# A change to a kernel

A Trainium2 kernel in Tile for eight cores. Each change is traced through the code before it is run; then its result is given, and at the end why.

## The inputs

From the reference program:

~~~python
kernel_name = 'mk_macaron_d1_jaxref_r8_3c3bdf'
~~~

The reference program's inputs, by name, type and shape, before any split over the cores:

~~~text
L0_attn_x: bfloat16 [1, 1024, 256]
L0_attn_Wq: bfloat16 [256, 256]
L0_attn_bq: bfloat16 [256]
L0_attn_Wk: bfloat16 [256, 64]
L0_attn_bk: bfloat16 [64]
L0_attn_Wv: bfloat16 [256, 64]
L0_attn_bv: bfloat16 [64]
L0_attn_Wo: bfloat16 [256, 256]
L0_attn_bo: bfloat16 [256]
L0_ffn_gate_w: bfloat16 [16, 256]
L0_ffn_sgate_w: bfloat16 [1, 256]
L0_ffn_w13: bfloat16 [16, 352, 256]
L0_ffn_w2: bfloat16 [16, 256, 176]
L0_ffn_shared_gate_up_w: bfloat16 [1408, 256]
L0_ffn_shared_down_w: bfloat16 [256, 704]
~~~

## The kernel

This version passes the check below.

~~~python
import numpy as np
import concourse.bass as bass
from concourse import mybir
from concourse.kernels.custom_comms.mesh import (
    tile_mesh_allgather_device,
    tile_mesh_alltoall_device,
)
F32, BF, I32 = mybir.dt.float32, mybir.dt.bfloat16, mybir.dt.int32
AF, ALU, AX = mybir.ActivationFunctionType, mybir.AluOpType, mybir.AxisListType
GROUPS = [list(range(8))]
CORES = ("core_a", "core_b", "hbm")
EPS = 1e-5
NI = 440
KI = 110
def input_shard_spec():
    return {
        "L0_ffn_w13": (CORES, None, None),
        "L0_ffn_w2": (CORES, None, None),
        "L0_ffn_shared_down_w": (None, CORES),
    }
def _core_table():
    tab = np.zeros((8, 128, 80), np.float32)
    p = np.arange(128)
    upper = p >= 64
    ab = (p % 32) // 16
    inv = 1.0 / 10000.0 ** (np.arange(0, 8, 2, dtype=np.float32) / 8)
    for c in range(8):
        pos = np.where(upper, 64 * (15 - c) + p - 64, 64 * c + p).astype(np.float32)
        f = np.outer(pos, inv.astype(np.float32))
        tab[c, :, 0:8] = np.repeat(np.cos(f), 2, axis=1)
        s = np.repeat(np.sin(f), 2, axis=1)
        s[:, 0::2] *= -1
        tab[c, :, 8:16] = s
        for i in range(1, 8):
            m = float(c + i < 8)
            k = i - 1
            tab[c, :, 16 + k] = np.where(ab == 0, 1 - m, m)
            tab[c, :, 23 + k] = np.where(ab == 1, m, 0)
            tab[c, :, 30 + k] = np.where(ab == 1, 1 - m, 0)
            tab[c, :, 37 + k] = m
            tab[c, :, 44 + k] = np.where(upper, 1 - m, 0)
            tab[c, :, 51 + k] = np.where(upper, 0, 1 - m)
            tab[c, :, 58 + k] = np.where(upper, 1, m)
            tab[c, :, 65 + k] = np.where(upper, 0, 1 - m)
        tab[c, :, 72] = ab == 0
        tab[c, :, 73] = ab == 1
    return tab
def _static_table():
    t = np.zeros((128, 392), np.float32)
    p = np.arange(128)
    t[:, 0:128] = np.eye(128)
    q = np.arange(64)
    t[:, 128:192] = (p[:, None] % 64) == q[None]
    t[:, 192:256] = np.where(p[:, None] < 64, 1.0, (p[:, None] - 64) <= q[None])
    t[:, 256:320] = np.where(p[:, None] < 64, p[:, None] <= q[None], 0.0)
    for ab in range(2):
        for j in range(4):
            for d in range(9):
                t[32 * j + 16 * (1 - ab) + d, 320 + 36 * ab + 9 * j + d] = 1.0
    return t
def kernel(tc, ins, outs):
    nc = tc.nc
    import ml_dtypes
    ins = {k: v.ap() if hasattr(v, "ap") and callable(v.ap) else v[:] for k, v in ins.items()}
    core_tab = nc.inline_tensor(_core_table(), name="core_tab")
    stat_tab = nc.inline_tensor(_static_table().astype(ml_dtypes.bfloat16), name="stat_tab")
    x_in = ins["L0_attn_x"][0]
    out = outs[0][0]
    mm, tr = nc.tensor.matmul, nc.tensor.transpose
    act, V = nc.scalar.activation, nc.vector
    from contextlib import ExitStack
    with ExitStack() as es:
        cp = es.enter_context(tc.sbuf_pool(name="consts", bufs=1))
        wk = es.enter_context(tc.sbuf_pool(name="work", bufs=3))
        stat = cp.tile([128, 392], BF, name="stat")
        xin = cp.tile([128, 8, 256], BF, name="xin")
        w13n = cp.tile([88, 8, 256], BF, name="w13n")
        shn = cp.tile([88, 2, 256], BF, name="shn")
        w2n = cp.tile([128, 2, NI], BF, name="w2n")
        gn = cp.tile([19, 256], BF, name="gn")
        tab = cp.tile([128, 80], F32, name="tab")
        xown = cp.tile([128, 256], BF, name="xown")
        wqkv = cp.tile([128, 2, 704], BF, name="wqkv")
        bqkv = cp.tile([1, 704], BF, name="bqkv")
        wo = cp.tile([128, 2, 256], BF, name="wo")
        bo = cp.tile([1, 256], BF, name="bo")
        ones = cp.tile([1, 128], BF, name="ones")
        ET = mybir.EngineType
        w13 = ins["L0_ffn_w13"].flatten_outer_dims()
        w2 = ins["L0_ffn_w2"]
        shw = ins["L0_ffn_shared_gate_up_w"]
        xA = x_in[0:512].rearrange("(r p) h -> p r h", p=64)
        xB = x_in[512:1024].rearrange("(r p) h -> p r h", p=64)[:, ::-1]
        ld = tc.manual_schedule(engines={ET.SP, ET.PE, ET.Activation, ET.DVE})
        es.enter_context(ld)
        nc.sync.dma_start(out=xin[0:64, 0:4], in_=xA[:, 0:4])
        nc.scalar.dma_start(out=xin[64:128, 0:4], in_=xB[:, 0:4])
        nc.sync.dma_start(out=stat[:], in_=stat_tab[:])
        nc.scalar.dma_start(out=w13n[:], in_=w13.rearrange("(q p) h -> p q h", p=88))
        nc.sync.dma_start(out=xin[0:64, 4:8], in_=xA[:, 4:8])
        nc.scalar.dma_start(out=xin[64:128, 4:8], in_=xB[:, 4:8])
        nc.sync.dma_start(out=gn[0:16], in_=ins["L0_ffn_gate_w"][:])
        nc.sync.dma_start(out=gn[18:19], in_=ins["L0_ffn_sgate_w"][:])
        for e in range(2):
            nc.sync.dma_start(
                out=w2n[:, :, e * 176 : (e + 1) * 176],
                in_=w2[e].rearrange("(k p) i -> p k i", p=128),
            )
        nc.sync.dma_start(
            out=w2n[:, :, 352:440],
            in_=ins["L0_ffn_shared_down_w"].rearrange("(k p) i -> p k i", p=128),
        )
        pid = nc.gpsimd.partition_id()
        nc.gpsimd.dma_start(out=gn[16:18], in_=ins["L0_ffn_gate_w"][bass.ds(pid * 2, 2)])
        nc.gpsimd.dma_start(out=shn[:], in_=shw.rearrange("(t r) h -> r t h", t=2)[bass.ds(pid * 88, 88)])
        nc.gpsimd.dma_start(out=tab[:], in_=core_tab[bass.ds(pid, 1)].rearrange("o p f -> (o p) f"))
        nc.gpsimd.dma_start(out=xown[0:64], in_=x_in[bass.ds(pid * 64, 64)])
        nc.gpsimd.dma_start(out=xown[64:128], in_=x_in[bass.ds(960 - pid * 64, 64)])
        nc.sync.dma_start(out=wqkv[:, :, 192:448], in_=ins["L0_attn_Wq"].rearrange("(k p) n -> p k n", p=128))
        nc.sync.dma_start(out=wqkv[:, :, 0:64], in_=ins["L0_attn_Wk"].rearrange("(k p) n -> p k n", p=128))
        nc.sync.dma_start(out=wqkv[:, :, 64:128], in_=ins["L0_attn_Wv"].rearrange("(k p) n -> p k n", p=128))
        nc.sync.dma_start(out=bqkv[:, 192:448], in_=ins["L0_attn_bq"].unsqueeze(0))
        nc.sync.dma_start(out=bqkv[:, 0:64], in_=ins["L0_attn_bk"].unsqueeze(0))
        nc.sync.dma_start(out=bqkv[:, 64:128], in_=ins["L0_attn_bv"].unsqueeze(0))
        nc.sync.dma_start(out=wo[:], in_=ins["L0_attn_Wo"].rearrange("(k p) n -> p k n", p=128))
        nc.sync.dma_start(out=bo[:], in_=ins["L0_attn_bo"].unsqueeze(0))
        for o in range(2):
            for dst, a, n in ((128, 0, 64), (448, 192, 256)):
                nc.gpsimd.tensor_copy(
                    wqkv[:, :, dst + o : dst + n : 2], wqkv[:, :, a + 1 - o : a + n : 2]
                )
                nc.gpsimd.tensor_copy(bqkv[:, dst + o : dst + n : 2], bqkv[:, a + 1 - o : a + n : 2])
        ident = stat[:, 0:128]
        istack = stat[:, 128:192]
        zer = cp.tile([128, 512], BF, name="zer")
        V.memset(zer[:], 0.0)
        V.memset(ones[:], 1.0)
        epsb = cp.tile([128, 1], F32, name="epsb")
        V.memset(epsb[:], EPS)
        w2T = cp.tile([128, 4, 256], BF, name="w2T")
        V.memset(w2T[96:128], 0.0)
        qpad = cp.tile([128, 8, 4, 2, 2, 8], BF, name="qpad")
        V.memset(qpad[:], 0.0)
        vst = cp.tile([128, 9, 8, 32], BF, name="vst")
        V.memset(vst[:], 0.0)
        WT = cp.tile([128, 2, 2 * NI], BF, name="WT")
        gT = cp.tile([128, 2, 19], BF, name="gT")
        WTall = cp.tile([128, 8, 2, 2 * NI], BF, name="WTall")
        w2Tall = cp.tile([128, 8, 4, 256], BF, name="w2Tall")
        xnT = cp.tile([128, 8, 2, 128], BF, name="xnT")
        part = cp.tile([128, 8, 256], BF, name="part")
        got = cp.tile([128, 8, 256], BF, name="got")
        LNEXP = lambda: nc.scalar.preload_act_table_set("natural_log_exp_and_others")
        SILU = lambda: nc.scalar.preload_act_table_set("silu_and_others")
        def rsqrt(var, dst, n):
            l = wk.tile([128, n], F32, tag="l%d" % n, name="l")
            act(l[:], var, AF.Ln, bias=epsb[:])
            act(dst, l[:], AF.Exp, scale=-0.5)
        def router(lg, n, own, coef_e, coef_s):
            ne = own[1] - own[0]
            ncol = max(16, own[1])
            top = wk.tile([128, n, 8], F32, tag="top", name="top")
            ls = wk.tile([128, n, 18], F32, tag="ls", name="ls")
            th = wk.tile([128, n, 19], F32, tag="th", name="th")
            for t in range(n):
                V.max(top[:, t], lg[:, t, 0:16])
            act(th[:, :, 18:19], lg[:, :, ncol : ncol + 1], AF.Tanh, scale=0.5)
            V.tensor_tensor(
                ls[:, :, 0:ncol], lg[:, :, 0:ncol], top[:, :, 0:1].to_broadcast([128, n, ncol]), ALU.subtract
            )
            act(th[:, :, 0:ncol], ls[:, :, 0:ncol], AF.Tanh, scale=0.5)
            mk = wk.tile([128, n, ne], F32, tag="mk", name="mk")
            V.tensor_tensor(
                mk[:], lg[:, :, own[0] : own[1]], top[:, :, 3:4].to_broadcast([128, n, ne]), ALU.is_ge
            )
            V.tensor_scalar(coef_s, th[:, :, 18:19], 0.25, 0.25, ALU.mult, ALU.add)
            dn = wk.tile([128, n, 18], F32, tag="dn", name="dn")
            V.tensor_scalar(dn[:, :, 0:ncol], th[:, :, 0:ncol], -1.0, 1.0, ALU.mult, ALU.add)
            rc = wk.tile([128, n, 18], F32, tag="rc", name="rc")
            V.reciprocal(rc[:, :, 0:ncol], dn[:, :, 0:ncol])
            ex = wk.tile([128, n, 18], F32, tag="ex", name="ex")
            V.scalar_tensor_tensor(
                ex[:, :, 0:ncol], th[:, :, 0:ncol], 1.0, rc[:, :, 0:ncol], ALU.add, ALU.mult
            )
            sm = wk.tile([128, n, 1], F32, tag="sm", name="sm")
            V.tensor_reduce(sm[:], ex[:, :, 0:16], AX.X, ALU.add)
            V.scalar_tensor_tensor(mk[:], ex[:, :, own[0] : own[1]], 0.5, mk[:], ALU.mult, ALU.mult)
            rs = wk.tile([128, n, 1], F32, tag="rs", name="rs")
            V.reciprocal(rs[:], sm[:])
            V.tensor_tensor(coef_e, mk[:], rs[:].to_broadcast([128, n, ne]), ALU.mult)
        def ffn_gu(ps, xT, wt):
            g = ps.tile([128, NI], F32, tag="g", name="g", bufs=2)
            u = ps.tile([128, NI], F32, tag="u", name="u", bufs=2)
            for k in range(2):
                mm(g[:], lhsT=xT[k], rhs=wt[:, k, 0:NI], start=k == 0, stop=k == 1)
            for k in range(2):
                mm(u[:], lhsT=xT[k], rhs=wt[:, k, NI : 2 * NI], start=k == 0, stop=k == 1)
            sg = wk.tile([128, NI], BF, tag="sg", name="sg")
            act(sg[:], g[:], AF.Silu)
            return sg, u
        def ffn_tr(ps, gu, coefs):
            sg, u = gu
            h = wk.tile([128, NI], BF, tag="h", name="h")
            for (a, b), cf in zip(((0, 176), (176, 352), (352, 440)), coefs):
                V.scalar_tensor_tensor(h[:, a:b], sg[:, a:b], cf, u[:, a:b], ALU.mult, ALU.mult)
            hp = ps.tile([128, 4, 128], BF, tag="hp", name="hp", bufs=2)
            for k in range(4):
                tr(hp[0:KI, k], h[:, k * KI : (k + 1) * KI], ident)
            hT = wk.tile([KI, 4, 128], BF, tag="hT", name="hT")
            nc.scalar.copy(hT[:], hp[0:KI])
            return hT
        def ffn_down(hT, w2t, out_ps, start, stop):
            for k in range(4):
                mm(out_ps, lhsT=hT[:, k], rhs=w2t[0:KI, k], start=start and k == 0, stop=stop and k == 3)
        def ffn(ps, n, xT, wt, w2t, coefs, out_ps, start, stop, done, first=None):
            gus, hTs = {}, {}
            gus[0] = ffn_gu(ps, xT(0), wt(0))
            for t in range(n + 1):
                if t + 1 < n:
                    gus[t + 1] = ffn_gu(ps, xT(t + 1), wt(t + 1))
                if t == 0 and first:
                    first()
                if t >= 1:
                    o = out_ps(t - 1)
                    ffn_down(hTs.pop(t - 1), w2t(t - 1), o, start(t - 1), stop(t - 1))
                if t < n:
                    hTs[t] = ffn_tr(ps, gus.pop(t), coefs(t))
                if t >= 1:
                    done(t - 1, o)
        with tc.psum_pool(name="psA", bufs=1) as ps:
            LNEXP()
            mv = cp.tile([128, 8, 2], F32, name="mv")
            rstd = cp.tile([128, 8], F32, name="rstd")
            lg = ps.tile([128, 8, 19], F32, tag="lg", name="lg", bufs=1)
            wrm = ps.tile([128, 512], F32, tag="g", name="wrm", bufs=2)
            for i in range(9):
                mm(wrm[:], lhsT=zer[:, 0:128], rhs=zer[:], start=True, stop=True)
            coef = cp.tile([128, 8, 3], F32, name="coef")
            def ln_stats(b):
                for t in range(4 * b, 4 * b + 4):
                    st = wk.tile([128, 6], F32, tag="st", name="st")
                    V.bn_stats(st[:], xin[:, t])
                    V.bn_aggr(mv[:, t], st[:])
                rsqrt(mv[:, 4 * b : 4 * b + 4, 1], rstd[:, 4 * b : 4 * b + 4], 4)
            def ln_norm(t):
                xn = wk.tile([128, 256], BF, tag="xn", name="xn", bufs=8)
                V.tensor_scalar(xn[:], xin[:, t], mv[:, t, 0:1], rstd[:, t : t + 1], ALU.subtract, ALU.mult)
                return xn
            def ln_tr(t, xn):
                xp = ps.tile([128, 2, 128], BF, tag="hp", name="xp", bufs=2)
                for k in range(2):
                    tr(xp[:, k], xn[:, k * 128 : (k + 1) * 128], ident)
                nc.scalar.copy(xnT[:, t], xp[:])
            def logits(t):
                for k in range(2):
                    mm(lg[:, t], lhsT=xnT[:, t, k], rhs=gT[:, k], start=k == 0, stop=k == 1)
            blocks = [w13n[:, 0], w13n[:, 1], w13n[:, 4], w13n[:, 5], shn[:, 0]]
            blocks += [w13n[:, 2], w13n[:, 3], w13n[:, 6], w13n[:, 7], shn[:, 1]]
            ln_stats(0)
            xns = [ln_norm(t) for t in range(4)]
            gp = ps.tile([128, 2, 20], BF, tag="hp", name="gp", bufs=2)
            for k in range(2):
                tr(gp[:, k, 0:19], gn[:, k * 128 : (k + 1) * 128], ident[0:19, 0:19])
            nc.scalar.copy(gT[:], gp[:, :, 0:19])
            ln_stats(1)
            for k in range(2):
                wp = ps.tile([128, 2 * NI], BF, tag="u", name="wp", bufs=2)
                for i, blk in enumerate(blocks):
                    tr(wp[:, i * 88 : (i + 1) * 88], blk[:, k * 128 : (k + 1) * 128], ident[0:88, 0:88])
                nc.scalar.copy(WT[:, k], wp[:])
            SILU()
            for t in range(4):
                ln_tr(t, xns[t])
                if t:
                    logits(t - 1)
            logits(3)
            router(lg[:, 0:4], 4, (16, 18), coef[:, 0:4, 0:2], coef[:, 0:4, 2:3])
            tile_mesh_allgather_device(tc, WTall[:], WT[:], "R p k f -> S p R k f", replica_groups=GROUPS)
            def second_half():
                w2p = ps.tile([KI, 4, 256], BF, tag="out", name="w2p", bufs=1)
                for hh in range(2):
                    for k in range(4):
                        tr(w2p[:, k, hh * 128 : (hh + 1) * 128], w2n[:, hh, k * KI : (k + 1) * KI], ident)
                V.tensor_copy(w2T[0:KI], w2p[:])
                xns = [ln_norm(t) for t in range(4, 8)]
                for t in range(4, 8):
                    ln_tr(t, xns[t - 4])
                    if t > 4:
                        logits(t - 1)
                logits(7)
                router(lg[:, 4:8], 4, (16, 18), coef[:, 4:8, 0:2], coef[:, 4:8, 2:3])
            def part_out(t, o):
                V.tensor_copy(part[:, t], o)
            ffn(
                ps, 8, lambda t: [xnT[:, t, k] for k in range(2)], lambda t: WT, lambda t: w2T,
                lambda t: [coef[:, t, i : i + 1] for i in range(3)],
                lambda t: ps.tile([128, 256], F32, tag="out", name="op", bufs=1)[:],
                lambda t: True, lambda t: True, part_out, second_half,
            )
            tile_mesh_alltoall_device(tc, got[:], part[:], replica_groups=GROUPS)
            LNEXP()
            V.memset(vst[:, 0, :, 8], 1.0)
            V.memset(vst[:, 8, :, 24], 1.0)
            for i in range(1, 8):
                V.tensor_copy(vst[:, i, :, 8], tab[:, 57 + i : 58 + i].to_broadcast([128, 8]))
                V.tensor_copy(vst[:, i, :, 24], tab[:, 64 + i : 65 + i].to_broadcast([128, 8]))
        def layernorm(x, dst, nm):
            st = wk.tile([128, 6], F32, tag="st", name="st")
            V.bn_stats(st[:], x)
            m = cp.tile([128, 2], F32, name=nm + "mv")
            V.bn_aggr(m[:], st[:])
            l = cp.tile([128, 1], F32, name=nm + "l")
            rsqrt(m[:, 1:2], l[:], 1)
            V.tensor_scalar(dst, x, m[:, 0:1], l[:], ALU.subtract, ALU.mult)
        x1 = cp.tile([128, 256], F32, name="x1")
        x2 = cp.tile([128, 256], F32, name="x2")
        kvs = cp.tile([128, 256], BF, name="kvs")
        kva = cp.tile([128, 8 * 256], BF, name="kva")
        onT = cp.tile([128, 2, 128], BF, name="onT")
        with tc.psum_pool(name="psB", bufs=1) as ps:
            rs = ps.tile([128, 256], F32, tag="misc", name="rs", bufs=2)
            for r in range(8):
                mm(rs[:], lhsT=ident, rhs=got[:, r], start=r == 0, stop=r == 7)
            V.tensor_tensor(x1[:], xown[:], rs[:], ALU.add)
            xn2 = cp.tile([128, 256], BF, name="xn2")
            layernorm(x1[:], xn2[:], "n2")
            xp = ps.tile([128, 2, 128], BF, tag="misc", name="xp", bufs=2)
            for k in range(2):
                tr(xp[:, k], xn2[:, k * 128 : (k + 1) * 128], ident)
            xT2 = cp.tile([128, 2, 128], BF, name="xT2")
            nc.scalar.copy(xT2[:], xp[:])
            xTaa = cp.tile([128, 2, 2, 64], BF, name="xTaa")
            V.tensor_copy(xTaa[:], xp[:, :, 0:64].unsqueeze(2).to_broadcast([128, 2, 2, 64]))
            kvq = ps.tile([128, 2, 512], F32, tag="S", name="kvq", bufs=3)
            kv, qq = kvq[:, 0], kvq[:, 1]
            for a, b, lt, dst in (
                (0, 192, None, kv[:, 0:192]),
                (64, 128, xTaa, kv[:, 192:256]),
                (192, 704, None, qq),
            ):
                for k in range(2):
                    l = xT2[:, k] if lt is None else xTaa[:, k].rearrange("p a b -> p (a b)")
                    mm(dst, lhsT=l, rhs=wqkv[:, k, a:b], start=k == 0, stop=False)
                mm(dst, lhsT=ones[:], rhs=bqkv[:, a:b], start=False, stop=True)
            cos, sin = tab[:, 0:8], tab[:, 8:16]
            def rope(x, xr, n, nm):
                t1 = cp.tile([128, n, 8], F32, name=nm + "1")
                t2 = cp.tile([128, n, 8], F32, name=nm + "2")
                for t, v, w in ((t1, x, cos), (t2, xr, sin)):
                    V.tensor_tensor(
                        t[:], v.rearrange("p (n d) -> p n d", d=8), w.unsqueeze(1).to_broadcast([128, n, 8]), ALU.mult
                    )
                return t1, t2
            nc.scalar.copy(kvs[:, 128:192], kv[:, 64:128])
            nc.scalar.copy(kvs[:, 192:256], kv[:, 192:256])
            k1, k2 = rope(kv[:, 0:64], kv[:, 128:192], 8, "kr")
            kpad = cp.tile([128, 4, 2, 16], BF, name="kpad")
            k1v = k1[:].rearrange("p (j s) d -> p j (s d)", j=4).unsqueeze(2).to_broadcast([128, 4, 2, 16])
            k2v = k2[:].rearrange("p (j s) d -> p j (s d)", j=4).unsqueeze(2).to_broadcast([128, 4, 2, 16])
            V.tensor_tensor(kpad[:], k1v, k2v, ALU.add)
            ktp = ps.tile([128, 128], BF, tag="misc", name="ktp", bufs=2)
            tr(ktp[:], kpad[:].rearrange("p j a x -> p (j a x)"), ident)
            nc.scalar.copy(kvs[:, 0:128], ktp[:])
            tile_mesh_allgather_device(
                tc, kva[:].rearrange("p (r f) -> p r f", r=8), kvs[:], "R p f -> S p R f", replica_groups=GROUPS
            )
            q1, q2 = rope(qq[:, 0:256], qq[:, 256:512], 32, "qr")
            q1v = q1[:].rearrange("p (j s h) d -> p j s h d", j=4, s=2)
            q2v = q2[:].rearrange("p (j s h) d -> p j s h d", j=4, s=2)
            for s in range(2):
                for ab in range(2):
                    P = slice(64 * ab, 64 * ab + 64)
                    dst = qpad[P, s * 4 : s * 4 + 4, :, ab, s, :].rearrange("p h j d -> p j h d")
                    V.tensor_tensor(dst, q1v[P, :, s], q2v[P, :, s], ALU.add)
            kd1 = cp.tile([128, 128], BF, name="kd1")
            kd2 = cp.tile([128, 64], BF, name="kd2")
            V.tensor_scalar(kd1[:], kvs[:, 0:128], tab[:, 73:74], None, ALU.mult)
            V.tensor_scalar(kd2[:], kvs[:, 0:64], tab[:, 72:73], None, ALU.mult)
            qmp = ps.tile([128, 512], F32, tag="misc", name="qmp", bufs=2)
            for sh in range(8):
                mm(qmp[:, sh * 64 : (sh + 1) * 64], lhsT=qpad[:, sh].rearrange("p j a s d -> p (j a s d)"), rhs=istack, start=True, stop=True)
            qm = cp.tile([128, 512], BF, name="qm")
            nc.scalar.copy(qm[:, 0:256], qmp[:, 0:256])
            V.tensor_copy(qm[:, 256:512], qmp[:, 256:512])
            vab = kvs[:, 128:192].rearrange("p (g d) -> p g d", g=8)
            V.tensor_copy(vst[:, 0, :, 0:8], vab)
            V.tensor_copy(vst[0:64, 8, :, 16:24], vab[0:64])
            acc = ps.tile([128, 512], F32, tag="misc", name="acc", bufs=2)
            scale = float(1.0 / np.sqrt(8.0))
            vpid = nc.vector.partition_id()
            order = [0, 8] + list(range(1, 8))
            def prep(i):
                if i == 0:
                    return kd1
                if i == 8:
                    return kd2
                off = V.snap(((vpid + i) % 8) * 256)
                kst = wk.tile([128, 128], BF, tag="kst", name="kst")
                t3 = wk.tile([128, 64], BF, tag="t3", name="t3")
                ka = kva[:, bass.ds(off, 64)]
                kb = kva[:, bass.ds(off + 64, 64)]
                V.tensor_scalar(kst[:, 0:64], ka, tab[:, 15 + i : 16 + i], None, ALU.mult)
                V.tensor_scalar(t3[:], kb, tab[:, 22 + i : 23 + i], None, ALU.mult)
                V.scalar_tensor_tensor(kst[:, 64:128], ka, tab[:, 29 + i : 30 + i], t3[:], ALU.mult, ALU.add)
                v1 = kva[:, bass.ds(off + 128, 64)].rearrange("p (g d) -> p g d", g=8)
                v2 = kva[:, bass.ds(off + 192, 64)].rearrange("p (g d) -> p g d", g=8)
                t4 = wk.tile([128, 8, 8], BF, tag="t4", name="t4")
                V.tensor_scalar(t4[:], v1, tab[:, 36 + i : 37 + i], None, ALU.mult)
                V.scalar_tensor_tensor(vst[:, i, :, 0:8], v2, tab[:, 43 + i : 44 + i], t4[:], ALU.mult, ALU.add)
                V.tensor_scalar(vst[:, i, :, 16:24], v1, tab[:, 50 + i : 51 + i], None, ALU.mult)
                return kst
            def scores(i, kst):
                K = 64 if i == 8 else 128
                P_ = wk.tile([128, 4, 512], BF, tag="P", name="P")
                for jj in range(2):
                    S = ps.tile([128, 2, 512], F32, tag="S", name="S", bufs=3)
                    for x in range(2):
                        j = jj * 2 + x
                        R = slice(32 * j, 32 * j + 32)
                        mm(S[0:K, x], lhsT=kst[R, 0:K], rhs=qm[R], start=True, stop=True)
                    act(P_[0:K, 2 * jj : 2 * jj + 2], S[0:K], AF.Exp, scale=scale)
                    if i in (0, 8):
                        msk = stat[0:K, 192:256] if i == 0 else stat[0:K, 256:320]
                        pv = P_[0:K, 2 * jj : 2 * jj + 2].rearrange("p j (x q) -> p (j x) q", q=64)
                        V.tensor_tensor(pv, pv, msk.unsqueeze(1).to_broadcast([K, 16, 64]), ALU.mult)
                return P_
            def values(n, i, P_):
                K = 64 if i == 8 else 128
                for s in range(2):
                    for j in range(4):
                        mm(
                            acc[32 * j : 32 * j + 32, s * 256 : (s + 1) * 256],
                            lhsT=vst[0:K, i, 2 * j + s], rhs=P_[0:K, j, s * 256 : (s + 1) * 256],
                            start=(n == 0 and s == 0), stop=(n == 8), skip_group_check=True,
                        )
            prev = None
            for n, i in enumerate(order):
                cur = (n, i, scores(i, prep(i)))
                if prev:
                    values(*prev)
                prev = cur
            values(*prev)
            oT = cp.tile([128, 512], BF, name="oT")
            nc.scalar.copy(oT[:, 0:256], acc[:, 0:256])
            V.tensor_copy(oT[:, 256:512], acc[:, 256:512])
            ot = ps.tile([128, 8, 4, 9], F32, tag="S", name="ot", bufs=3)
            for sh in range(8):
                for ab in range(2):
                    mm(
                        ot[64 * ab : 64 * ab + 64, sh].rearrange("p j d -> p (j d)"),
                        lhsT=oT[:, sh * 64 : (sh + 1) * 64], rhs=stat[:, 320 + 36 * ab : 356 + 36 * ab],
                        start=True, stop=True, skip_group_check=True,
                    )
            rz = cp.tile([128, 8, 4, 1], F32, name="rz")
            V.reciprocal(rz[:], ot[:, :, :, 8:9])
            on = cp.tile([128, 4, 2, 4, 8], BF, name="on")
            for s in range(2):
                V.tensor_tensor(
                    on[:, :, s].rearrange("p j h d -> p h j d"), ot[:, s * 4 : s * 4 + 4, :, 0:8],
                    rz[:, s * 4 : s * 4 + 4].to_broadcast([128, 4, 4, 8]), ALU.mult,
                )
            onf = on[:].rearrange("p j s h d -> p (j s h d)")
            op = ps.tile([128, 2, 128], BF, tag="misc", name="onp", bufs=2)
            for k in range(2):
                tr(op[:, k], onf[:, k * 128 : (k + 1) * 128], ident)
            V.tensor_copy(onT[:, 0], op[:, 0])
            nc.scalar.copy(onT[:, 1], op[:, 1])
            tile_mesh_allgather_device(tc, w2Tall[:], w2T[:], "R p k f -> S p R k f", replica_groups=GROUPS)
        with tc.psum_pool(name="psC", bufs=1) as ps:
            yo = ps.tile([128, 256], F32, tag="out", name="yo", bufs=1)
            for k in range(2):
                mm(yo[:], lhsT=onT[:, k], rhs=wo[:, k], start=k == 0, stop=False)
            mm(yo[:], lhsT=ones[:], rhs=bo[:], start=False, stop=True)
            V.tensor_tensor(x2[:], x1[:], yo[:], ALU.add)
            xn3 = cp.tile([128, 256], BF, name="xn3")
            layernorm(x2[:], xn3[:], "n3")
            SILU()
            xp = ps.tile([128, 2, 128], BF, tag="hp", name="xp", bufs=2)
            for k in range(2):
                tr(xp[:, k], xn3[:, k * 128 : (k + 1) * 128], ident)
            xT3 = cp.tile([128, 2, 128], BF, name="xT3")
            V.tensor_copy(xT3[:], xp[:])
            g17 = cp.tile([128, 2, 17], BF, name="g17")
            nc.gpsimd.tensor_copy(g17[:, :, 0:16], gT[:, :, 0:16])
            nc.gpsimd.tensor_copy(g17[:, :, 16:17], gT[:, :, 18:19])
            lg = ps.tile([128, 1, 17], F32, tag="lg", name="lg2", bufs=1)
            for k in range(2):
                mm(lg[:, 0], lhsT=xT3[:, k], rhs=g17[:, k], start=k == 0, stop=k == 1)
            coef2 = cp.tile([128, 1, 17], F32, name="coef2")
            router(lg, 1, (0, 16), coef2[:, :, 0:16], coef2[:, :, 16:17])
            yp = ps.tile([128, 256], F32, tag="out", name="yp", bufs=1)
            ffn(
                ps, 8, lambda r: [xT3[:, k] for k in range(2)], lambda r: WTall[:, r], lambda r: w2Tall[:, r],
                lambda r: [coef2[:, 0, 2 * r : 2 * r + 1], coef2[:, 0, 2 * r + 1 : 2 * r + 2], coef2[:, 0, 16:17]],
                lambda r: yp[:], lambda r: r == 0, lambda r: r == 7, lambda r, o: None,
            )
            yb = cp.tile([128, 256], BF, name="yb")
            V.tensor_tensor(yb[:], x2[:], yp[:], ALU.add)
            ya = cp.tile([128, 8, 256], BF, name="ya")
            tile_mesh_allgather_device(tc, ya[:], yb[:], "R p f -> S p R f", replica_groups=GROUPS)
            nc.sync.dma_start(out=out[0:512].rearrange("(r p) h -> p r h", p=64), in_=ya[0:64])
            nc.scalar.dma_start(out=out[512:1024].rearrange("(r p) h -> p r h", p=64)[:, ::-1], in_=ya[64:128])
~~~

## The check

Each version is built for the chip and then run in the instruction-level simulator with its race detector on. The run must end, and the outputs must be finite and agree with the reference within bounds. A version can fail by a data race, a semaphore race, a deadlock, NaN or inf, wrong values, a read of memory that it has not written, or a refusal by the build. The simulator fills memory that was never written with NaN and refuses most reads of bytes that still belong to an earlier tile. Tile gives a tile its slot at its first write; tiles of one tag take their slots in the order in which the code first writes them, while other ready work may be reordered; a deadlock over slots is found when the kernel is built.

## Change 1, to the kernel above

~~~diff
--- before.py
+++ after.py
@@ -95,10 +95,10 @@
         es.enter_context(ld)
         nc.sync.dma_start(out=xin[0:64, 0:4], in_=xA[:, 0:4])
         nc.scalar.dma_start(out=xin[64:128, 0:4], in_=xB[:, 0:4])
+        nc.sync.dma_start(out=xin[0:64, 4:8], in_=xA[:, 4:8])
         nc.sync.dma_start(out=stat[:], in_=stat_tab[:])
+        nc.scalar.dma_start(out=xin[64:128, 4:8], in_=xB[:, 4:8])
         nc.scalar.dma_start(out=w13n[:], in_=w13.rearrange("(q p) h -> p q h", p=88))
-        nc.sync.dma_start(out=xin[0:64, 4:8], in_=xA[:, 4:8])
-        nc.scalar.dma_start(out=xin[64:128, 4:8], in_=xB[:, 4:8])
         nc.sync.dma_start(out=gn[0:16], in_=ins["L0_ffn_gate_w"][:])
         nc.sync.dma_start(out=gn[18:19], in_=ins["L0_ffn_sgate_w"][:])
         for e in range(2):
@@ -165,6 +165,7 @@
             for t in range(n):
                 V.max(top[:, t], lg[:, t, 0:16])
             act(th[:, :, 18:19], lg[:, :, ncol : ncol + 1], AF.Tanh, scale=0.5)
+            yield
             V.tensor_tensor(
                 ls[:, :, 0:ncol], lg[:, :, 0:ncol], top[:, :, 0:1].to_broadcast([128, n, ncol]), ALU.subtract
             )
@@ -174,20 +175,50 @@
                 mk[:], lg[:, :, own[0] : own[1]], top[:, :, 3:4].to_broadcast([128, n, ne]), ALU.is_ge
             )
             V.tensor_scalar(coef_s, th[:, :, 18:19], 0.25, 0.25, ALU.mult, ALU.add)
+            yield
             dn = wk.tile([128, n, 18], F32, tag="dn", name="dn")
             V.tensor_scalar(dn[:, :, 0:ncol], th[:, :, 0:ncol], -1.0, 1.0, ALU.mult, ALU.add)
+            yield
             rc = wk.tile([128, n, 18], F32, tag="rc", name="rc")
             V.reciprocal(rc[:, :, 0:ncol], dn[:, :, 0:ncol])
+            yield
             ex = wk.tile([128, n, 18], F32, tag="ex", name="ex")
             V.scalar_tensor_tensor(
                 ex[:, :, 0:ncol], th[:, :, 0:ncol], 1.0, rc[:, :, 0:ncol], ALU.add, ALU.mult
             )
+            yield
             sm = wk.tile([128, n, 1], F32, tag="sm", name="sm")
             V.tensor_reduce(sm[:], ex[:, :, 0:16], AX.X, ALU.add)
             V.scalar_tensor_tensor(mk[:], ex[:, :, own[0] : own[1]], 0.5, mk[:], ALU.mult, ALU.mult)
             rs = wk.tile([128, n, 1], F32, tag="rs", name="rs")
             V.reciprocal(rs[:], sm[:])
             V.tensor_tensor(coef_e, mk[:], rs[:].to_broadcast([128, n, ne]), ALU.mult)
+        def newton(var, dst, n):
+            s0 = 0.5 ** (4.0 / 9.0)
+            s1 = -2.0 * s0**3
+            ve = wk.tile([128, n], F32, tag="ve", name="ve")
+            V.tensor_scalar(ve[:], var, EPS, None, ALU.add)
+            yield
+            z = wk.tile([128, n], F32, tag="z", name="z")[:]
+            V.tensor_scalar(z.bitcast(I32), ve[:].bitcast(I32), -0.5, 1593760480.0, ALU.mult, ALU.add)
+            yield
+            for s in (s0, s1):
+                t = wk.tile([128, n], F32, tag="nt", name="t")
+                V.tensor_tensor(t[:], z, ve[:], ALU.mult)
+                yield
+                V.tensor_tensor(t[:], t[:], z, ALU.mult)
+                yield
+                z2 = dst if s == s1 else wk.tile([128, n], F32, tag="zz", name="zz")[:]
+                V.scalar_tensor_tensor(z2, t[:], 3.0 * s * s, z, ALU.subtract, ALU.mult)
+                yield
+                z = z2
+        def weave(steps, fill=()):
+            fill = list(fill)
+            for _ in steps:
+                if fill:
+                    fill.pop(0)()
+            for f in fill:
+                f()
         def ffn_gu(ps, xT, wt):
             g = ps.tile([128, NI], F32, tag="g", name="g", bufs=2)
             u = ps.tile([128, NI], F32, tag="u", name="u", bufs=2)
@@ -228,69 +259,81 @@
                 if t >= 1:
                     done(t - 1, o)
         with tc.psum_pool(name="psA", bufs=1) as ps:
-            LNEXP()
+            SILU()
             mv = cp.tile([128, 8, 2], F32, name="mv")
             rstd = cp.tile([128, 8], F32, name="rstd")
             lg = ps.tile([128, 8, 19], F32, tag="lg", name="lg", bufs=1)
             wrm = ps.tile([128, 512], F32, tag="g", name="wrm", bufs=2)
-            for i in range(9):
-                mm(wrm[:], lhsT=zer[:, 0:128], rhs=zer[:], start=True, stop=True)
+            def warm(n, w=512):
+                for i in range(n):
+                    mm(wrm[:, 0:w], lhsT=zer[:, 0:128], rhs=zer[:, 0:w], start=True, stop=True)
+            warm(9)
             coef = cp.tile([128, 8, 3], F32, name="coef")
-            def ln_stats(b):
-                for t in range(4 * b, 4 * b + 4):
-                    st = wk.tile([128, 6], F32, tag="st", name="st")
-                    V.bn_stats(st[:], xin[:, t])
-                    V.bn_aggr(mv[:, t], st[:])
-                rsqrt(mv[:, 4 * b : 4 * b + 4, 1], rstd[:, 4 * b : 4 * b + 4], 4)
-            def ln_norm(t):
-                xn = wk.tile([128, 256], BF, tag="xn", name="xn", bufs=8)
-                V.tensor_scalar(xn[:], xin[:, t], mv[:, t, 0:1], rstd[:, t : t + 1], ALU.subtract, ALU.mult)
-                return xn
-            def ln_tr(t, xn):
+            sts, xns = {}, {}
+            def stats(t):
+                sts[t] = wk.tile([128, 6], F32, tag="st", name="st", bufs=8)
+                V.bn_stats(sts[t][:], xin[:, t])
+            def norm(t):
+                xns[t] = wk.tile([128, 256], BF, tag="xn", name="xn", bufs=8)
+                V.tensor_scalar(xns[t][:], xin[:, t], mv[:, t, 0:1], rstd[:, t : t + 1], ALU.subtract, ALU.mult)
+            def ln_tr(t):
                 xp = ps.tile([128, 2, 128], BF, tag="hp", name="xp", bufs=2)
                 for k in range(2):
-                    tr(xp[:, k], xn[:, k * 128 : (k + 1) * 128], ident)
+                    tr(xp[:, k], xns[t][:, k * 128 : (k + 1) * 128], ident)
                 nc.scalar.copy(xnT[:, t], xp[:])
             def logits(t):
                 for k in range(2):
                     mm(lg[:, t], lhsT=xnT[:, t, k], rhs=gT[:, k], start=k == 0, stop=k == 1)
             blocks = [w13n[:, 0], w13n[:, 1], w13n[:, 4], w13n[:, 5], shn[:, 0]]
             blocks += [w13n[:, 2], w13n[:, 3], w13n[:, 6], w13n[:, 7], shn[:, 1]]
-            ln_stats(0)
-            xns = [ln_norm(t) for t in range(4)]
+            for t in range(4):
+                stats(t)
+            for t in range(4):
+                V.bn_aggr(mv[:, t], sts[t][:])
+            weave(
+                newton(mv[:, 0:4, 1], rstd[:, 0:4], 4),
+                [lambda t=t: stats(t) for t in range(4, 8)]
+                + [lambda t=t: V.bn_aggr(mv[:, t], sts[t][:]) for t in range(4, 8)],
+            )
+            weave(newton(mv[:, 4:8, 1], rstd[:, 4:8], 4), [lambda t=t: norm(t) for t in range(4)])
             gp = ps.tile([128, 2, 20], BF, tag="hp", name="gp", bufs=2)
             for k in range(2):
                 tr(gp[:, k, 0:19], gn[:, k * 128 : (k + 1) * 128], ident[0:19, 0:19])
             nc.scalar.copy(gT[:], gp[:, :, 0:19])
-            ln_stats(1)
             for k in range(2):
                 wp = ps.tile([128, 2 * NI], BF, tag="u", name="wp", bufs=2)
                 for i, blk in enumerate(blocks):
                     tr(wp[:, i * 88 : (i + 1) * 88], blk[:, k * 128 : (k + 1) * 128], ident[0:88, 0:88])
                 nc.scalar.copy(WT[:, k], wp[:])
-            SILU()
+            warm(3)
             for t in range(4):
-                ln_tr(t, xns[t])
+                ln_tr(t)
                 if t:
                     logits(t - 1)
             logits(3)
-            router(lg[:, 0:4], 4, (16, 18), coef[:, 0:4, 0:2], coef[:, 0:4, 2:3])
             tile_mesh_allgather_device(tc, WTall[:], WT[:], "R p k f -> S p R k f", replica_groups=GROUPS)
             def second_half():
                 w2p = ps.tile([KI, 4, 256], BF, tag="out", name="w2p", bufs=1)
                 for hh in range(2):
                     for k in range(4):
                         tr(w2p[:, k, hh * 128 : (hh + 1) * 128], w2n[:, hh, k * KI : (k + 1) * KI], ident)
-                V.tensor_copy(w2T[0:KI], w2p[:])
-                xns = [ln_norm(t) for t in range(4, 8)]
-                for t in range(4, 8):
-                    ln_tr(t, xns[t - 4])
-                    if t > 4:
-                        logits(t - 1)
-                logits(7)
-                router(lg[:, 4:8], 4, (16, 18), coef[:, 4:8, 0:2], coef[:, 4:8, 2:3])
+                weave(
+                    router(lg[:, 0:4], 4, (16, 18), coef[:, 0:4, 0:2], coef[:, 0:4, 2:3]),
+                    [lambda t=t: norm(t) for t in range(4, 8)],
+                )
+                nc.scalar.copy(w2T[0:KI], w2p[:])
+            def later(t):
+                if t == 0:
+                    for t in range(4, 8):
+                        ln_tr(t)
+                        if t > 4:
+                            logits(t - 1)
+                    logits(7)
+                if t == 1:
+                    weave(router(lg[:, 4:8], 4, (16, 18), coef[:, 4:8, 0:2], coef[:, 4:8, 2:3]))
             def part_out(t, o):
                 V.tensor_copy(part[:, t], o)
+                later(t)
             ffn(
                 ps, 8, lambda t: [xnT[:, t, k] for k in range(2)], lambda t: WT, lambda t: w2T,
                 lambda t: [coef[:, t, i : i + 1] for i in range(3)],
@@ -299,6 +342,8 @@
             )
             tile_mesh_alltoall_device(tc, got[:], part[:], replica_groups=GROUPS)
             LNEXP()
+            wrm = ps.tile([128, 512], F32, tag="g", name="wrm2", bufs=2)
+            warm(11)
             V.memset(vst[:, 0, :, 8], 1.0)
             V.memset(vst[:, 8, :, 24], 1.0)
             for i in range(1, 8):
@@ -318,9 +363,14 @@
         kva = cp.tile([128, 8 * 256], BF, name="kva")
         onT = cp.tile([128, 2, 128], BF, name="onT")
         with tc.psum_pool(name="psB", bufs=1) as ps:
+            wrm = ps.tile([128, 512], F32, tag="S", name="wrm3", bufs=3, padded_shape=[128, 1024])
+            def warm(n, w=512):
+                for i in range(n):
+                    mm(wrm[:, 0:w], lhsT=zer[:, 0:128], rhs=zer[:, 0:w], start=True, stop=True)
             rs = ps.tile([128, 256], F32, tag="misc", name="rs", bufs=2)
             for r in range(8):
                 mm(rs[:], lhsT=ident, rhs=got[:, r], start=r == 0, stop=r == 7)
+            warm(9)
             V.tensor_tensor(x1[:], xown[:], rs[:], ALU.add)
             xn2 = cp.tile([128, 256], BF, name="xn2")
             layernorm(x1[:], xn2[:], "n2")
@@ -331,17 +381,18 @@
             nc.scalar.copy(xT2[:], xp[:])
             xTaa = cp.tile([128, 2, 2, 64], BF, name="xTaa")
             V.tensor_copy(xTaa[:], xp[:, :, 0:64].unsqueeze(2).to_broadcast([128, 2, 2, 64]))
-            kvq = ps.tile([128, 2, 512], F32, tag="S", name="kvq", bufs=3)
-            kv, qq = kvq[:, 0], kvq[:, 1]
+            kv = ps.tile([128, 512], F32, tag="misc", name="kv", bufs=2)
+            qq = ps.tile([128, 512], F32, tag="misc", name="qq", bufs=2)
             for a, b, lt, dst in (
                 (0, 192, None, kv[:, 0:192]),
                 (64, 128, xTaa, kv[:, 192:256]),
-                (192, 704, None, qq),
+                (192, 704, None, qq[:]),
             ):
                 for k in range(2):
                     l = xT2[:, k] if lt is None else xTaa[:, k].rearrange("p a b -> p (a b)")
                     mm(dst, lhsT=l, rhs=wqkv[:, k, a:b], start=k == 0, stop=False)
                 mm(dst, lhsT=ones[:], rhs=bqkv[:, a:b], start=False, stop=True)
+            warm(4, 256)
             cos, sin = tab[:, 0:8], tab[:, 8:16]
             def rope(x, xr, n, nm):
                 t1 = cp.tile([128, n, 8], F32, name=nm + "1")
@@ -364,6 +415,7 @@
             tile_mesh_allgather_device(
                 tc, kva[:].rearrange("p (r f) -> p r f", r=8), kvs[:], "R p f -> S p R f", replica_groups=GROUPS
             )
+            warm(4, 256)
             q1, q2 = rope(qq[:, 0:256], qq[:, 256:512], 32, "qr")
             q1v = q1[:].rearrange("p (j s h) d -> p j s h d", j=4, s=2)
             q2v = q2[:].rearrange("p (j s h) d -> p j s h d", j=4, s=2)
@@ -419,11 +471,15 @@
                         R = slice(32 * j, 32 * j + 32)
                         mm(S[0:K, x], lhsT=kst[R, 0:K], rhs=qm[R], start=True, stop=True)
                     act(P_[0:K, 2 * jj : 2 * jj + 2], S[0:K], AF.Exp, scale=scale)
-                    if i in (0, 8):
-                        msk = stat[0:K, 192:256] if i == 0 else stat[0:K, 256:320]
-                        pv = P_[0:K, 2 * jj : 2 * jj + 2].rearrange("p j (x q) -> p (j x) q", q=64)
-                        V.tensor_tensor(pv, pv, msk.unsqueeze(1).to_broadcast([K, 16, 64]), ALU.mult)
                 return P_
+            def mask(i, P_):
+                if i not in (0, 8):
+                    return
+                K = 64 if i == 8 else 128
+                msk = stat[0:K, 192:256] if i == 0 else stat[0:K, 256:320]
+                for jj in range(2):
+                    pv = P_[0:K, 2 * jj : 2 * jj + 2].rearrange("p j (x q) -> p (j x) q", q=64)
+                    V.tensor_tensor(pv, pv, msk.unsqueeze(1).to_broadcast([K, 16, 64]), ALU.mult)
             def values(n, i, P_):
                 K = 64 if i == 8 else 128
                 for s in range(2):
@@ -433,9 +489,12 @@
                             lhsT=vst[0:K, i, 2 * j + s], rhs=P_[0:K, j, s * 256 : (s + 1) * 256],
                             start=(n == 0 and s == 0), stop=(n == 8), skip_group_check=True,
                         )
-            prev = None
+            prev, kst = None, prep(0)
             for n, i in enumerate(order):
-                cur = (n, i, scores(i, prep(i)))
+                cur = (n, i, scores(i, kst))
+                if n < 8:
+                    kst = prep(order[n + 1])
+                mask(*cur[1:])
                 if prev:
                     values(*prev)
                 prev = cur
@@ -487,7 +546,7 @@
             for k in range(2):
                 mm(lg[:, 0], lhsT=xT3[:, k], rhs=g17[:, k], start=k == 0, stop=k == 1)
             coef2 = cp.tile([128, 1, 17], F32, name="coef2")
-            router(lg, 1, (0, 16), coef2[:, :, 0:16], coef2[:, :, 16:17])
+            weave(router(lg, 1, (0, 16), coef2[:, :, 0:16], coef2[:, :, 16:17]))
             yp = ps.tile([128, 256], F32, tag="out", name="yp", bufs=1)
             ffn(
                 ps, 8, lambda r: [xT3[:, k] for k in range(2)], lambda r: WTall[:, r], lambda r: w2Tall[:, r],
~~~

### Trace

1. Hunks in order.
 - Loads: the `xin` 4:8 DMAs move earlier on the SP and ACT queues.
 - `router` becomes a generator with five `yield`s.
 - `newton` is new (wk tags ve, z, nt, zz, all [128,4] F32), and so is `weave`.
 - psA: `SILU()` replaces `LNEXP()`; `warm`, `stats` (st, bufs=8), `norm` and `later` are new; `w2T` is copied by ACT; router calls move; `wrm2` takes tag g.
 - psB: `wrm3` on tag S; `kv` and `qq` move from S to misc; `mask` is split out of `scores`; `prep` runs one trip ahead.
 - psC: the router call is woven.

2. Loads. Each DMA names the same bytes of `xin`. Its readers, `V.bn_stats(sts[t][:], xin[:, t])` and the `V.tensor_scalar` in `norm`, still follow in code, so the dependency tracker sees the writer ahead of its readers. Closed.

3. Is any generator left unrun? `router(` appears three times (second_half, `later`, psC), each inside `weave(...)`. `newton(` appears twice, both inside `weave`. `for _ in steps` runs a generator to its end, and `for f in fill: f()` drains what remains. No body is skipped.

4. First weave by hand. `newton` yields after ve, after the z seed, and three times in each of two trips: 8 yields. The fill holds stats 4..7 and bn_aggr 4..7: 8 items. Each is popped once, so `mv[:, 4:8]` is written before the second `newton` reads it. `rstd[:, 0:4]` is written ahead of the eighth yield, and the second weave's `norm(0..3)` come after it. In second_half the router yields 5 times against 4 norms; `rstd[:, 4:8]` is already complete there.

5. Does newton yield 1/sqrt? Put z = s·y. Then (z²v − 3s²)·z = s³·y·(y²v − 3) = −2s³·y_next, with y_next the ordinary Newton step. s0 = 0.5^(4/9) = 0.7349, and s0³ = 0.3969, so s1 = −0.7937 = −2·s0³: the scale after trip one. After trip two the factor is −2·s1³ = −2·(−0.5) = 1. The seed: the usual constant 1597463007 plus log2(s0)·2^23 = −3728270 gives 1593734737; the code has 1593760480, a difference of 25743 out of 2^23, under 1 percent. Two trips take a few percent error to about 1e-5. For v near 1 the int result is about 1.06e9, under 2^31. The Trainium skill's VectorE page says integers are computed in fp32, exact only below 2^24; the lost low bits, about 64 counts, are harmless in a seed. `s == s1` selects `dst` only on the second trip, since s0 and s1 differ. The values hold.

6. Slots for newton: nt takes four first writes over 3 buffers, each finished within its trip; zz one per call; z one per call. The seed is written through `z.bitcast(I32)` and read as F32 on the same bytes. `st` has 8 buffers for 8 tiles. Later `layernorm` requests tag st without `bufs`; how the builder treats the differing count is not printed, and no fault follows from the shown lines.

7. Activation tables. With `rsqrt` gone from psA, ACT needs Tanh, Silu and copies there, the same functions that ran after `SILU()` before. `LNEXP()` still precedes the psB layernorm and Exp.

8. Does ffn read `xnT` or `coef` too early? Trip t=0: gus[0], gus[1], second_half (router 0:4, w2T), then ffn_tr(0) reads coef 0. Trip t=1: gus[2], ffn_down(0), ffn_tr(1), done(0), `later(0)`: ln_tr 4..7 and logits 4..7. Trip t=2: gus[3], then `later(1)`: router 4:8. Trip t=3: gus[4] reads `xnT[:, 4]`, written two trips back. Trip t=4: ffn_tr(4) reads coef 4, written at t=2. Inside `later` the loop rebinds t to 7, so `t == 1` fails in that call, as it should. At t=8, done(7) enters no branch. Order holds.

9. psA PSUM: g 2, u 2, hp 2, out 1, lg 1 = 8 banks. `wrm` keeps one g slot through `warm(3)`; g(0) takes the other and g(1) the freed one. `w2p` on out is released by the ACT copy, which precedes `op`'s first matmul in code. That copy waits only on PE transposes already issued and the DVE memset of `w2T[96:128]`; Tanh ahead of it waits on earlier logits and DVE work. No circular wait. In `later(0)`, xp tiles alternate in hp with ACT copies in the same order. Logits 4..7 clear bits over the lg bank while router 0:4 reads it: clearing touches bits, not data, per the Trainium skill's PSUM page, and the bank dependency orders PE after the readers.

10. psB PSUM: S is 3 × 4096 B = 6 banks; misc is 2 × 2048 B = 2; total 8. misc in first-write order: rs, xp, kv, qq, ktp, qmp, acc, onp. kv takes rs's slot (read by the x1 add); qq takes xp's (both copies feed kv's matmuls); ktp takes kv's. Are all kv reads issued by then? The two ACT copies and the k rope precede `tr(ktp...)`. qmp and acc take the slots of qq, read by the q rope before qpad, and of ktp, already copied to kvs, in whichever order these come free. No cycle.

11. `wrm3` fills one S slot until the last `warm(4, 256)`, before any score tile. `warm` sees the rebound `wrm` each time, including `wrm2`. Its operands come from `zer`, memset earlier, and the output is unread. kv's two column groups in one bank run one after the other, so the second start clears bits of a finished group.

12. Scores. n=0: scores(0,kd1), prep(8) returns kd2, mask(0). n=1: scores(8,kd2), prep(1), mask(8), values(0). n=2: scores(1), prep(2), values(8). n=8: no prep, values of i=6, then the closing values of i=7. Is P_ masked before use? mask(*cur[1:]) passes (i, P_) one trip before its values. The jj slices cover all four j. prep(1) holds DVE for the gather, whose input kvs was finished earlier, so no loop forms. kst and P have 3 buffers for at most two live tiles.

13. Weighing: every new read has its writer ahead of it, both PSUM totals are 8, and no slot wait closes a ring. The riskiest new access is gus[4]'s read of `xnT[:, 4]`, closed by `later(0)` at t=1. Residual doubt rests on the differing `st` buffer count and the int32 seed. The forecast is a pass.

Verdict before the run: it passes the check (chance of passing: 82 in 100).

### Result

The version was refused by the build.

~~~text
AssertionError: In a pool, same tags must have the same bufs, align_bytes and offset, but bufs 3 != 8 or align_bytes 32 != 32 or offset None != None for st
~~~

## Trying a fix

Step 6 noted the differing count but found no fault. The message settles it: in pool `wk`, `layernorm` asks tag `st` with the default 3, while the new `stats` fixed 8. Equal counts are required; raising `layernorm` to 8 keeps the eight tiles of `stats` alive and adds no slot.

~~~diff
--- before.py
+++ after.py
@@ -351,5 +351,5 @@
                 V.tensor_copy(vst[:, i, :, 24], tab[:, 64 + i : 65 + i].to_broadcast([128, 8]))
         def layernorm(x, dst, nm):
-            st = wk.tile([128, 6], F32, tag="st", name="st")
+            st = wk.tile([128, 6], F32, tag="st", name="st", bufs=8)
             V.bn_stats(st[:], x)
             m = cp.tile([128, 2], F32, name=nm + "mv")
~~~

Both requests for tag `st` now name 8 buffers, and the other tags of `wk`, `psA`, `psB` and `psC` each keep one count. The slot total stays what `stats` had set. What the refusal may have hidden is the padded `wrm3` on tag S, the bitcast seed of `newton`, or a slot wait in the new order. Counted from the code, each looks closed, so a pass is likely. Chance of passing: 85 in 100.

The patched version passed the check.

The run confirms that one count for `st` lets the build finish and that the whole change then passes the check; the patched version was not run on a chip. The patch cures the fault and gives up no part of the change: `layernorm` now draws on the same eight buffers as `stats`. A tag of its own for the tile in `layernorm` would be another place to mend. No run tested any hunk alone.

## Why change 1 failed

The slots of one tag in a pool form a single set, so every `tile()` call with that tag must ask for the same count. The message states this rule as the builder's assertion, which asks the same of `align_bytes` and `offset`; those two agree here, so only the count is at fault. Before the change, `ln_stats` and `layernorm` both left `bufs` out, and both took the default of the pool opened with `tc.sbuf_pool(name="work", bufs=3)`.

On a chip. The build refuses this version, so no program exists and nothing reaches a chip.

The trace in hindsight. Step 6 failed. It saw the pair, "Later `layernorm` requests tag st without `bufs`", and then closed with "no fault follows from the shown lines". The printed code hinted at the rule: tags that give `bufs` in several calls repeat the same number at each, as with `hp` and `g` at 2 and `S` at 3. Step 13 repeated the point as "Residual doubt" and still forecast a pass.

The slot, bank and weave counts in the other steps are not contradicted by the refusal; the pass of the patched version agrees with them.

To carry over. When a change adds `bufs=` to one `tile()` call, find every other call with that tag in the same pool, including helpers that the diff does not touch, and check that all resolve to the same count, the pool default included. Do the same for `align_bytes` and `offset` where a call sets them.
